# A change to a kernel

A Trainium2 kernel in raw Bass. Each change is traced through the code before it is run; then its result is given, and at the end why.

## The inputs

From the reference program:

~~~python
kernel_name = 'mk_seq_postln_d2_jaxref_r8_1ee4e5'
~~~

The reference program's inputs, by name, type and shape:

~~~text
L0_attn_x: float32 [4, 1024, 128]
L0_attn_W0: float32 [256, 128]
L0_attn_b0: float32 [256]
L0_attn_W1: float32 [256, 128]
L0_attn_b1: float32 [256]
L0_ffn_wg: float32 [8, 128]
L0_ffn_w1: float32 [8, 256, 128]
L0_ffn_w3: float32 [8, 256, 128]
L0_ffn_w2: float32 [8, 128, 256]
L1_attn_Wq: float32 [128, 512]
L1_attn_Wk: float32 [128, 64]
L1_attn_Wv: float32 [128, 64]
L1_attn_Wo: float32 [256, 128]
L1_ffn_gate_w: float32 [8, 128]
L1_ffn_gate_b: float32 [8]
L1_ffn_w1: float32 [8, 128, 256]
L1_ffn_b1: float32 [8, 256]
L1_ffn_w2: float32 [8, 256, 128]
L1_ffn_b2: float32 [8, 128]
~~~

## The kernel

This version passes the check below. Parts that the changes do not touch are left out, as marked.

~~~python
from contextlib import ExitStack
import numpy as np
import concourse.bass as bass
from concourse import mybir
F32 = mybir.dt.float32
F32R = mybir.dt.float32r
ALU = mybir.AluOpType
ACT = mybir.ActivationFunctionType
AX = mybir.AxisListType
P = 128
BATCH = 4
SEQ = 1024
CH = 512
NC = SEQ // CH
NT = SEQ // P
TPC = CH // P
E = 8
HALF = 2
UNITS = NC * E * HALF
LAG = 4
NU, NB, NX = 4, 6, 8
NP = 3
QT = 2
NQ = NT // QT
PAIRS = 5
HEADS, KV, HD = 8, 2, 32
G = HEADS // KV
ROT = HD // 4
RH = ROT // 2
NH = HEADS + KV
QKV = HEADS * HD + 2 * KV * HD
# ... lines 32 to 40 stand in the diff
    return k // NT * (NT - 1) + k % NT
def unit(n):
    c, eh = divmod(n, E * HALF)
    return c, eh, slice(c * CH, (c + 1) * CH)
def woven(main, side, start, every, close=1):
    out, side, due = [], list(side), start
    for n, step in enumerate(main):
        out.append(step)
        if n >= due and side:
            out.append(side.pop(0))
# ... lines 51 to 74 stand in the diff
    out = [("stack", 0), ("stack", 1)] + turns[0] + [("stack", 2)] + turns[1] + [("stack", 3)]
    return out + woven(turns[2] + turns[3], maxima[:MU // 2], 0, 1) + maxima[MU // 2:] + [("row", 0)]
def attention_steps():
    out, m = [], MU
    for k in range(KV * NC * NT):
        gc, t = divmod(k, NT)
        for q in range(4):
            if q % 2 == 0:
                out.append(("scores", k, q // 2))
            elif k >= 1 and q == 1:
                out.append(("values", k - 1))
            elif k >= 1:
                out.append(("sum", k - 1))
            for _ in range((2, 1, 2, 1)[q]):
                if gc < KV * NC - 1 and m < MU * (gc + 2):
                    out.append(("max", m))
                    m += 1
        if gc < KV * NC - 1 and t == NT - 2:
            out.append(("row", gc + 1))
        if gc >= 1 and t < 4:
# ... lines 95 to 106 stand in the diff
    def sb(name, shape, dt=F32, at=None):
        size = int(np.prod(shape[1:])) * 4
# ... lines 109 to 115 left out
    with ctx:
# ... lines 117 to 119 left out
        ps = ctx.enter_context(nc.psum_tensor("ps", [P, 8, CH], F32))
        x_seq = sb("x_seq", [P, SEQ])
        gru_w = sb("gru_w", [P, 2, 2 * P])
        gru_b = sb("gru_b", [P, 2, 2])
        gru_hb = sb("gru_hb", [P, 2, 2])
        route_w = sb("route_w", [P, 2, E])
        route_b = sb("route_b", [P, E])
        up_w = [sb(f"up_w{i}", [P, 2, E * 2 * P], F32R) for i in range(2)]
# ... lines 128 to 130 left out
        down_b = sb("down_b", [2 * E, P])
        qkv_w = sb("qkv_w", [P, QKV])
        ogate_w = sb("ogate_w", [P, HEADS * HD])
        out_w = sb("out_w", [P, KV, P])
# ... lines 135 to 138 left out
        rank = sb("rank", [P, E])
# ... lines 140 to 142 left out
        xT = [sb(f"xT{i}", [P, SEQ]) for i in range(3)]
        xh0, xl0 = sb("xh0", [P, SEQ], F32R), sb("xl0", [P, SEQ], F32R)
        xh2, xl2 = sb("xh2", [P, SEQ], F32R), sb("xl2", [P, SEQ], F32R)
        xh, xl = {0: xh0, 2: xh2}, {0: xl0, 2: xl2}
        resid = sb("resid", [P, SEQ])
        x_tok = sb("x_tok", [P, NT, P])
        out_tok = sb("out_tok", [P, NT, P])
        g_r = sb("g_r", [P, CH], at=where["out_tok"])
# ... lines 151 to 154 left out
        r8 = [sb(f"r8_{i}", [P, NT, E]) for i in range(6)]
        r1 = [sb(f"r1_{i}", [P, NT]) for i in range(6)]
        wstack = sb("wstack", [P, NT, 2 * E], F32R)
        wT = [sb(f"wT{i}", [2 * E, SEQ], F32R) for i in range(2)]
        mpart = sb("mpart", [P, KV, G, NT, NC])
# ... lines 160 to 162 left out
        gT = sb("gT", [P, KV, SEQ])
        rden = sb("rden", [P, TPC, G])
        dsum = sb("dsum", [P, CH])
        val = sb("val", [P, NT, KV * HD])
        qk = sb("qk", [P, NT, NH * HD])
        g_a = sb("g_a", [P, CH], at=where["qk"])
        g_z = sb("g_z", [P, CH], at=where["qk"] + 4 * CH)
        g_s = sb("g_s", [P, CH], at=where["qk"] + 8 * CH)
        hid = sb("hid", [P, SEQ], at=where["qk"] + 12 * CH)
        kT = sb("kT", [3 * HD + 1, KV, SEQ], F32R)
        region = where["kT"]
        qT = sb("qT", [3 * HD + 1, KV * NC, G, CH], F32R)
# ... lines 175 to 183 left out
        e_hh = sb("e_hh", [P, NX, CH], F32R, at=region + 4 * CH * (1 + NU + NB))
        e_hl = sb("e_hl", [P, NX, CH], F32R, at=region + 4 * CH * (1 + NU + NB + NX))
# ... lines 186 to 196 stand in the diff
        names = [f"norm{i}_{x}" for i in range(4) for x in ("in", "turned", "var", "rstd", "done", "back")]
        names += [f"{x}{i}_made" for i in range(3) for x in ("xh", "xT", "xl")]
        names += [f"route{i}_{x}" for i in range(2) for x in ("mm", "logit", "exp", "weight", "turned", "wT")]
# ... lines 200 to 207 stand in the diff
        turn_sems = range(s[names[0]].num, s[names[-1]].num + 1)
        assert len(turn_sems) == len(names)
        raws = [("up0", up_w[0]), ("gate_up", gate_up_w), ("down0", down_w[0]),
                ("up1", up_w[1]), ("down1", down_w[1])]
        PAIR_ORDER = (PAIRS - 1,) + tuple(range(PAIRS - 1))
        def headT(pair, q):
# ... lines 214 to 224 stand in the diff
                return ordinal(m // MU) * MU + m % MU
            max_bank, before = {}, {}
# ... lines 227 to 244 left out
            with nc.Block() as block:
                @block.tensor
                def _(pe):
                    def mm3(to, w, k, xhi, xlo, start=True, stop=True):
                        cols = slice(k * P, (k + 1) * P)
                        pe.matmul(to, w[:, 0, cols], xhi, start=start, stop=False)
# ... lines 251 to 285 stand in the diff
                        pe.wait_ge(s[f"norm{i}_done"], c + 1)
# ... lines 287 to 308 stand in the diff
                        c, eh, tok = unit(n)
                        m = n // HALF
# ... lines 311 to 317 stand in the diff
                            pe.wait_ge(s[f"norm{1 + 2 * i}_in"], c)
# ... lines 319 to 333 stand in the diff
                            pe.wait_ge(s["pv_read"], KV * NC)
                        if n < UNITS:
                            c, eh, tok = unit(n)
                            if n % HALF == 0:
                                spread(0, n)
                            if n >= 2:
                                pe.wait_ge(s["mix0_h"], n - 1)
                            mm3(ps[:, 2 * (n % 2)], up_w[0], eh, xh0[:, tok], xl0[:, tok])
                            mm3(ps[:, 2 * (n % 2) + 1], gate_up_w, eh, xh0[:, tok], xl0[:, tok])\
                                .then_inc(s["mix0_mm"], 1)
# ... lines 344 to 385 stand in the diff
                            for t in range(QT):
                                mm = pe.transpose(ps[0:3 * HD, HEADB + n % 4, (j * QT + t) * P:(j * QT + t + 1) * P],
                                                  stack[:, q % 2, t, 2 * pair + j].bitcast(F32), ident[:])
                        mm.then_inc(s["heads_turned"], 1)
                    def max_(m):
                        g, j, t, c = max_unit(m)
                        n = max_ordinal(m)
                        if m == 0:
                            pe.wait_ge(s["headT_made"], NQ // NC * PAIRS)
                        if m == MU // NC:
                            pe.wait_ge(s["headT_made"], (NQ - 1) * PAIRS + 1)
                        if before[m]:
                            pe.wait_ge(s["max_red"], before[m])
                        if inverted[m]:
# ... lines 400 to 406 stand in the diff
                        pe.wait_ge(s["max_neg"], ordinal(gc) + 1)
                        pe.transpose(ps[0:G * TPC, MAXB, 0:P], mneg[:, gc], ident[:]).then_inc(s["mrow_turned"], 1)
                    def scores(k, p):
                        gc, t = divmod(k, NT)
                        if t == 0 and p == 0 and gc >= 1:
                            pe.wait_ge(s["mrow_placed"], 16 * (ordinal(gc) + 1))
                        for j in (2 * p, 2 * p + 1):
# ... lines 414 to 424 stand in the diff
                        for j in range(G):
                            mm = pe.matmul(ps[j * HD:(j + 1) * HD, OB], val[:, t, g * HD:(g + 1) * HD],
                                           prob[k % NP][:, j], start=t == 0, stop=t == NT - 1)
                        mm.then_inc(s["pv_mm"], 1)
# ... lines 429 to 439 left out
                    def invert(gc):
# ... lines 441 to 443 left out
                        mm.then_inc(s["den_turned"], 1)
                    def gated(gc):
                        pe.wait_ge(s["rden_made"], gc + 1)
                        for t in range(TPC):
                            for j in range(G):
                                mm = pe.matmul(ps[j * HD:(j + 1) * HD, DB[gc], t * P:(t + 1) * P],
# ... lines 450 to 460 stand in the diff
                               weights=weights, mix0=mix0, mix1=mix1, qkv=qkv, ogate=ogate, turn_heads=turn_heads,
                               max=max_, row=row, scores=scores, values=values, denominators=denominators,
                               invert=invert, gated=gated, project_out=project_out)
# ... lines 464 to 467 left out
                def _(act):
                    def split(n):
# ... lines 470 to 498 stand in the diff
                        if n >= NX:
                            act.wait_ge(s[f"mix{i}_down"], n - NX + 1)
                        act.activation(e_hh[:, n % NX], e_h[:, n % NB], ACT.Copy).then_inc(s[f"mix{i}_hi"], 1)
# ... lines 502 to 509 left out
                    def mix1(n):
                        if n == 0 and experts0:
                            act.wait_ge(s["mix0_down"], UNITS)
                        if n < UNITS:
                            eh = n % (E * HALF)
                            act.wait_ge(s["mix1_mm"], n + 1)
# ... lines 516 to 518 left out
                               .then_inc(s["mix1_act"], 1)
# ... lines 520 to 533 stand in the diff
                        act.wait_ge(s["rope_done"], q + 1)
                        if q >= 2:
                            act.wait_ge(s["heads_turned"], PAIRS * (q - 1))
                        x = qk[:, q * QT:(q + 1) * QT].rearrange("p t (h f) -> p t h f", f=HD)
                        act.activation(stack[:, q % 2, :, :, 0:HD], x, ACT.Copy).then_inc(s["stack_act"], 1)
# ... lines 539 to 567 left out
                def _(vec):
# ... lines 569 to 574 left out
                    def then(ins):
                        marked(ins)
                        last_marked()
                    def split(n):
                        vec.wait_ge(s["hi_made"], n + 1)
                        w = raws[n][1]
# ... lines 581 to 593 stand in the diff
                            marked(vec.scalar_tensor_tensor(g_s[:], g_s[:], 0.5, g_r[:], ALU.add, ALU.add))
# ... lines 595 to 602 left out
                        else:
# ... lines 604 to 606 left out
                            vec.scalar_tensor_tensor(to, to, 0.5, x_seq[:, c * CH:(c + 1) * CH], ALU.mult, ALU.add)\
# ... lines 608 to 614 stand in the diff
                            last = vec.bn_stats(stats[:, t], tile[t % TPC])
                        then(last)
                        for t in ts:
                            last = vec.bn_aggr(mv[:, t], stats[:, t])
                        then(last)
                        vec.tensor_scalar(var_eps[:, cs], mv[:, cs, 1], EPS, None, ALU.add)\
# ... lines 621 to 627 stand in the diff
                                                     ALU.subtract, ALU.mult)
                        last.then_inc(s[f"norm{i}_done"], 1)
                    def norm_back(i, c):
                        if i == 1:
# ... lines 632 to 656 stand in the diff
                            then(vec.tensor_tensor(eq, eq, ranks, ALU.mult))
# ... lines 658 to 664 stand in the diff
                            return
                        last_marked()
                        if part == 1:
                            first_of(pr, m1, oh1)
                        elif part == 2:
                            then(vec.scalar_tensor_tensor(ex, oh1, -2.0, pr, ALU.mult, ALU.add))
                            first_of(ex, m2, oh2)
                        elif part == 3:
                            then(vec.tensor_tensor(oh1, oh1, oh2, ALU.add))
                            marked(vec.tensor_tensor(pr, pr, oh1, ALU.mult))
                            if i == 0:
                                last_marked()
                                then(vec.tensor_tensor(sm, m1, m2, ALU.add))
                                then(vec.reciprocal(tmp, sm))
# ... lines 679 to 687 stand in the diff
                        if eh == E * HALF - 1:
                            if i == 0 and ("norm_turn", 2) in held:
                                vec.wait_ge(s["norm2_turned"], NC)
# ... lines 691 to 697 stand in the diff
                            vec.wait_ge(s["mix0_act"], n + 1)
# ... lines 699 to 701 left out
                            vec.tensor_tensor(e_h[:, n % NB], e_t[:], ps[:, 2 * (n % 2) + 1], ALU.mult)\
                               .then_inc(s["mix0_h"], 1)
# ... lines 704 to 706 left out
                    def mix1(n):
# ... lines 708 to 715 left out
                        if n >= LAG:
# ... lines 717 to 723 stand in the diff
                            vec.wait_ge(s["heads_turned"], PAIRS * (q - 1))
# ... lines 725 to 734 left out
                        vec.tensor_tensor(x2, x2c, x1s, ALU.add).then_inc(s["rope_done"], 1)
# ... lines 736 to 741 left out
                        vec.tensor_tensor(to[:, :, ks, 2 * HD:3 * HD], x[:, :, ks], hi[:, :, ks], ALU.subtract)\
                           .then_inc(s["stack_vec"], 1)
                    def max_(m):
                        g, j, t, c = max_unit(m)
                        vec.wait_ge(s["max_mm"], max_ordinal(m) + 1)
                        vec.tensor_reduce(mpart[:, g, j, t, c:c + 1], ps[:, max_bank[m]], AX.X, ALU.max)\
# ... lines 748 to 756 stand in the diff
                    def sum_(k):
# ... lines 758 to 765 left out
                        to = psum[1][:, 1]
# ... lines 767 to 773 stand in the diff
                    def invert(gc):
                        vec.wait_ge(s["den_turned"], gc + 1)
# ... lines 776 to 782 stand in the diff
                        vec.tensor_tensor(to, to, ps[:, DB[gc]], ALU.mult).then_inc(s["att_made"], 1)
# ... lines 784 to 790 stand in the diff
                               max=max_, row=row, sum=sum_, take_out=take_out, invert=invert,
                               gated=gated, project_out=project_out)
# ... lines 793 to 870 left out
        with nc.Block() as block:
# ... lines 872 to 890 left out
            def _(pool):
# ... lines 892 to 896 left out
                pool.affine_select(out=pick_f[:], in_=pick_f[:], compare_op=ALU.not_equal, fill=1.0,
                                   base=0, pattern=[[-1, E]], channel_multiplier=1).then_inc(const_made, 1)
# ... lines 899 to 916 stand in the diff
    split = lambda a: np.ascontiguousarray(a.astype(np.float32).reshape(NT, P, RH).transpose(1, 0, 2))
# ... lines 918 to 942 left out
def kernel(**inputs):
# ... lines 944 to 947 left out
    ins = {k: nc.dram_tensor(f"in_{k}", v.shape, mybir.dt.from_np(v.dtype), kind="ExternalInput").ap()
# ... lines 949 to 953 left out
~~~

## The check

Each version is built for the chip and then run in the instruction-level simulator with its race detector on. The run must end, and the outputs must be finite and agree with the reference within bounds. A version can fail by a data race, a semaphore race, a deadlock, NaN or inf, wrong values, a read of memory that it has not written, or a refusal by the build. The simulator fills memory that was never written with NaN and refuses most reads of bytes that still belong to an earlier tile. The race detector takes semaphore waits and drains, with what follows from them, as order. Queue order serves between TensorE's matmuls and transposes, except in the row-tile case below; on another engine it does not order a compute instruction's write after an earlier compute instruction's read, whatever the distance. It also counts as data races, when nothing orders them, two engines on one PSUM bank and 32-partition quadrant, reads included; two matmuls from different row tiles of one tiling mode into one bank and quadrant; and two Pool instructions in which different Q7 cores both read or both write the same 16 partitions, the cores being counted from each operand's start partition. A wait on an engine's compute instruction covers its earlier compute instructions. Most reads of SBUF or PSUM bytes last written under another tensor's name are refused, padding included.

## Change 1, to the kernel above

~~~diff
--- before.py
+++ after.py
@@ -32,9 +32,13 @@
 MU = G * TPC * NC
 EPS = 1e-5
 SCALE = float(HD) ** -0.5
+PROJ_OPS = TPC + KV
+def group_and_chunk(gc):
+    c, g = divmod(gc, KV)
+    return g, c
 def max_unit(m):
     gc, u = divmod(m, MU)
-    g, qc = divmod(gc, NC)
+    g, qc = group_and_chunk(gc)
     c, jt = divmod(u, G * TPC)
     return g, jt // TPC, qc * TPC + jt % TPC, c
 def summed(k):
@@ -51,24 +55,22 @@
             goes_on = side and side[0][0] in ("state", "choose") and side[0][-1] > 0
             due = n + (close if goes_on else every)
     return out + side
-def recurrence_steps():
+def recurrence_steps(c):
     out = []
-    for k in range(2 * NC):
-        out += [("gate", k), ("hidden", k)] + [("state", k, part) for part in range(4 + k // NC)]
-    return out + [("next_x",)] + norm_steps(0) + route_steps(0)
-def norm_steps(i):
-    out = []
-    for c in range(NC):
-        out += [("norm_turn", i, c), ("norm_apply", i, c)] + [("norm_back", i, c)] * (i < 3)
-    return out
-def route_steps(i):
-    return [("logits", i)] + [("choose", i, part) for part in range(5)] + [("weights", i, c) for c in range(NC)]
+    for k in (2 * c, 2 * c + 1):
+        out += [("gate", k), ("hidden", k)] + [("state", k, part) for part in range(4 + k % 2)]
+    return out + [("next_x",)] * (c == NC - 1) + norm_steps(0, c) + route_steps(0, c)
+def norm_steps(i, c):
+    return [("norm_turn", i, c), ("norm_apply", i, c)] + [("norm_back", i, c)] * (i < 3)
+def route_steps(i, c):
+    return [("logits", i, c)] + [("choose", i, c, part) for part in range(5)] + [("weights", i, c)]
 def first_expert_steps():
     return [("mix0", n) for n in range(UNITS + LAG)]
 def second_expert_steps():
     return [("mix1", n) for n in range(UNITS + LAG)]
-def project_steps():
-    return norm_steps(1) + [("qkv", t) for t in range(NT)] + [("ogate", k) for k in range(KV * NC)]
+def project_steps(c):
+    return norm_steps(1, c) + [("qkv", t) for t in range(c * TPC, (c + 1) * TPC)] \
+        + [("ogate", g, c) for g in range(KV)]
 def head_steps():
     turns = [[("turn_heads", q, n) for n in range(PAIRS)] for q in range(NQ)]
     maxima = [("max", m) for m in range(MU)]
@@ -95,12 +97,13 @@
             out.append((("take_out", "denominators", "invert", "gated")[t], gc - 1))
     last = KV * NC - 1
     return out + [("values", KV * NC * NT - 1), ("sum", KV * NC * NT - 1), ("take_out", last)]
-def join_steps():
+def last_part_steps():
     last = KV * NC - 1
-    return [("denominators", last), ("invert", last), ("gated", last)] + [("project_out", c) for c in range(NC)] \
-        + norm_steps(2) + route_steps(1)
+    return [(name, last) for name in ("denominators", "invert", "gated")]
+def join_steps(c):
+    return [("project_out", c)] + norm_steps(2, c) + route_steps(1, c)
 def last_norm_steps():
-    return norm_steps(3) + [("store", c) for c in range(NC)]
+    return norm_steps(3, 0) + norm_steps(3, 1) + [("store", c) for c in range(NC)]
 def build_network(nc, d, out):
     ctx = ExitStack()
     place = [nc.sbuf_base]
@@ -186,11 +189,7 @@
         assert max(ends) <= nc.sbuf_usable_end, (max(ends), nc.sbuf_usable_end)
         RNN, MAXB, OB, SB0 = 4, 0, 2, 5
         DB = (3,) * (KV * NC - 1) + (7,)
-        NORM_TURN = {0: 4, 1: 7, 2: 7, 3: 7}
-        NORM_BACK = {0: 4, 1: 3, 2: 7}
-        ROUTE = {0: 4, 1: 7}
-        SPREAD, DOWN, OUTB = 4, 6, 7
-        PROJ = (3, 7)
+        SPREAD, DOWN = 4, 6
         HEADB = 2
         const_made, vec_const = sem("const_made"), sem("vec_const")
         small_in, raw_in = sem("small_in"), [sem(f"raw_in{n}") for n in range(5)]
@@ -200,8 +199,8 @@
         names += [f"mix{i}_{x}" for i in range(2) for x in ("mm", "act", "h", "hi", "lo", "down")]
         names += """gate_mm gate_made hidden_mm hidden_made gru_state gru_sum vec_step
             hi_made lo_made
-            qkv_mm qkv_read rope_done stack_act stack_vec heads_turned headT_made
-            ogate_mm ogate_done max_mm max_red max_neg mrow_turned mrow_made mrow_placed
+            proj_mm proj_read rope_done stack_act stack_vec heads_turned headT_made
+            max_mm max_red max_neg mrow_turned mrow_made mrow_placed
             score_mm prob_made pv_mm pv_read pair_summed third_summed fourth_summed den_mm den_read den_turned rden_made
             rden_mm att_made wo_mm out_stored next_in ones_row""".split()
         s = {n: sem(n) for n in names}
@@ -214,11 +213,25 @@
             if pair < G * KV // 2:
                 g, j = divmod(2 * pair, G)
                 c, half = divmod(q, 2)
-                return qT[0:3 * HD, g * NC + c, j:j + 2, half * QT * P:(half + 1) * QT * P]
+                return qT[0:3 * HD, c * KV + g, j:j + 2, half * QT * P:(half + 1) * QT * P]
             return kT[0:3 * HD, :, q * QT * P:(q + 1) * QT * P]
         def turn(steps, b=None, nxt=None):
             held = set(x for st in steps for x in (st[0], st[:2]))
             attention, experts0, experts1 = "scores" in held, "mix0" in held, "mix1" in held
+            first, final = not attention, not experts0
+            x_of = {0: xT[0], 1: xT[1], 2: xT[0 if final else 2]}
+            xh_of, xl_of = ({0: a[0], 2: a[0 if final else 2]} for a in (xh, xl))
+            wT_of = (wT[0], wT[0 if final else 1])
+            def bank(what, c):
+                if what in ("gate", "norm0", "back0", "route0"):
+                    return 7 if first else RNN
+                if what in ("out", "norm2", "back2", "route1"):
+                    return (4, 3)[c] if final else 7
+                return 3 if what == "back1" and not (first and c == 0) else 7
+            def proj_bank(n):
+                return 7 if first and n < PROJ_OPS else (3, 7)[n % 2]
+            def proj_ordinal(t):
+                return t // TPC * PROJ_OPS + t % TPC
             def ordinal(gc):
                 return gc - 1 if gc else (KV * NC - 1 if attention else 0)
             def max_ordinal(m):
@@ -251,35 +264,39 @@
                         pe.matmul(to, w[:, 1, cols], xhi, start=False, stop=False)
                         return pe.matmul(to, w[:, 0, cols], xlo, start=False, stop=stop)
                     def gate(k):
-                        layer, c = divmod(k, NC)
+                        c, layer = divmod(k, 2)
                         if k == 0 and not attention:
                             pe.wait_ge(small_in, SMALL)
                             pe.wait_ge(const_made, 4)
                             pe.wait_ge(vec_const, 3)
                         if k >= 1:
                             pe.wait_ge(s["gru_state"], k)
+                        if layer == 0 and c >= 1:
+                            pe.wait_ge(s["route0_wT"], c)
                         x = (x_seq if layer == 0 else hid)[:, c * CH:(c + 1) * CH]
-                        pe.matmul(ps[:, RNN], gru_w[:, layer, 0:P], x, start=True, stop=True)\
+                        pe.matmul(ps[:, bank("gate", 0)], gru_w[:, layer, 0:P], x, start=True, stop=True)\
                           .then_inc(s["gate_mm"], 1)
                     def hidden(k):
-                        layer, c = divmod(k, NC)
+                        c, layer = divmod(k, 2)
                         pe.wait_ge(s["gate_made"], k + 1)
                         x = (x_seq if layer == 0 else hid)[:, c * CH:(c + 1) * CH]
-                        pe.matmul(ps[:, RNN], gru_w[:, layer, P:2 * P], x, start=True, stop=True)\
+                        pe.matmul(ps[:, bank("gate", 0)], gru_w[:, layer, P:2 * P], x, start=True, stop=True)\
                           .then_inc(s["hidden_mm"], 1)
                     def norm_turn(i, c):
-                        pe.wait_ge(s[f"norm{i}_in"], NC if i in (0, 2) else c + 1)
+                        pe.wait_ge(s[f"norm{i}_in"], c + 1)
                         if c >= 1:
                             pe.wait_ge(s[f"norm{i}_done"], c)
-                            if i in (0, 2):
-                                pe.wait_ge(s[f"xT{i}_made"], c)
+                            if i == 1:
+                                pe.wait_ge(s["proj_read"], c * PROJ_OPS)
                         elif i == 1 and experts1:
                             pe.wait_ge(s["route1_wT"], NC)
+                        elif i == 1:
+                            pe.wait_ge(s["route0_wT"], NC)
                         elif i == 3 and "ogate" in held:
-                            pe.wait_ge(s["ogate_done"], KV * NC)
+                            pe.wait_ge(s["proj_read"], NC * PROJ_OPS)
                         for t in range(TPC):
                             tok = (c * TPC + t) * P
-                            mm = pe.transpose(ps[:, NORM_TURN[i], t * P:(t + 1) * P],
+                            mm = pe.transpose(ps[:, bank(f"norm{i}", c), t * P:(t + 1) * P],
                                               resid[:, tok:tok + P], ident[:])
                         mm.then_inc(s[f"norm{i}_turned"], 1)
                     def norm_back(i, c):
@@ -287,22 +304,19 @@
                         if c >= 1:
                             pe.wait_ge(s[f"xT{i}_made"], c)
                         for t in range(TPC):
-                            mm = pe.transpose(ps[:, NORM_BACK[i], t * P:(t + 1) * P],
+                            mm = pe.transpose(ps[:, bank(f"back{i}", c), t * P:(t + 1) * P],
                                               x_tok[:, c * TPC + t], ident[:])
                         mm.then_inc(s[f"norm{i}_back"], 1)
-                    def logits(i):
-                        x = xT[2 * i]
-                        pe.wait_ge(s[f"xT{2 * i}_made"], NC)
-                        for t in range(NT):
-                            mm = pe.matmul(ps[:, ROUTE[i], t * E:(t + 1) * E], x[:, t * P:(t + 1) * P],
-                                           route_w[:, i], start=True, stop=True)
+                    def logits(i, c):
+                        pe.wait_ge(s[f"xT{2 * i}_made"], c + 1)
+                        for t in range(c * TPC, (c + 1) * TPC):
+                            mm = pe.matmul(ps[:, bank(f"route{i}", c), t * E:(t + 1) * E],
+                                           x_of[2 * i][:, t * P:(t + 1) * P], route_w[:, i], start=True, stop=True)
                         mm.then_inc(s[f"route{i}_mm"], 1)
                     def weights(i, c):
-                        pe.wait_ge(s[f"route{i}_weight"], 1)
-                        if c >= 1:
-                            pe.wait_ge(s[f"route{i}_wT"], c)
+                        pe.wait_ge(s[f"route{i}_weight"], c + 1)
                         for t in range(TPC):
-                            mm = pe.transpose(ps[0:2 * E, ROUTE[i], t * P:(t + 1) * P],
+                            mm = pe.transpose(ps[0:2 * E, bank(f"route{i}", c), t * P:(t + 1) * P],
                                               wstack[:, c * TPC + t].bitcast(F32), ident[:])
                         mm.then_inc(s[f"route{i}_turned"], 1)
                     def spread(i, n):
@@ -311,7 +325,7 @@
                         if m >= 2:
                             pe.wait_ge(s[f"mix{i}_h"], 2 * (m - 1))
                         pe.matmul(ps[:, SPREAD + m % 2], pick[:, eh // HALF:eh // HALF + 1].broadcast_to([2 * E, P]),
-                                  wT[i][:, tok], start=True, stop=True)
+                                  wT_of[i][:, tok], start=True, stop=True)
                     def down(i, n):
                         c, eh, tok = unit(n)
                         if eh == 0 and c >= 1:
@@ -319,15 +333,16 @@
                         if eh == 0 and i == 1:
                             if c == 0 and experts0:
                                 pe.wait_ge(s["norm1_in"], NC)
-                            pe.matmul(ps[:, DOWN], down_b[:], wT[1][:, tok].bitcast(F32), start=True, stop=False)
+                            pe.matmul(ps[:, DOWN], down_b[:], wT_of[1][:, tok].bitcast(F32), start=True, stop=False)
                         pe.wait_ge(s[f"mix{i}_hi"], n + 1)
                         pe.wait_ge(s[f"mix{i}_lo"], n + 1)
                         mm3(ps[:, DOWN], down_w[i], eh, e_hh[:, n % NX], e_hl[:, n % NX],
                             start=i == 0 and eh == 0, stop=eh == E * HALF - 1).then_inc(s[f"mix{i}_down"], 1)
                     def mix0(n):
+                        if n < UNITS and n % (E * HALF) == 0:
+                            pe.wait_ge(s["route0_wT"], unit(n)[0] + 1)
+                            pe.wait_ge(s["xl0_made"], unit(n)[0] + 1)
                         if n == 0:
-                            pe.wait_ge(s["route0_wT"], NC)
-                            pe.wait_ge(s["xl0_made"], NC)
                             if not attention:
                                 pe.wait_ge(s["lo_made"], len(raws))
                         if n == 1 and attention:
@@ -344,42 +359,41 @@
                         if n >= LAG:
                             down(0, n - LAG)
                     def mix1(n):
-                        if n == 0:
-                            pe.wait_ge(s["route1_wT"], NC)
-                            pe.wait_ge(s["xl2_made"], NC)
-                            if experts0:
-                                pe.wait_ge(s["mix0_h"], UNITS)
+                        if n < UNITS and n % (E * HALF) == 0:
+                            pe.wait_ge(s["route1_wT"], unit(n)[0] + 1)
+                            pe.wait_ge(s["xl2_made"], unit(n)[0] + 1)
+                        if n == 0 and experts0:
+                            pe.wait_ge(s["mix0_h"], UNITS)
+                        if n == 2 and final:
+                            pe.wait_ge(s["pv_read"], KV * NC)
                         if n < UNITS:
                             c, eh, tok = unit(n)
                             if n % HALF == 0:
                                 spread(1, n)
                             if n >= 3:
                                 pe.wait_ge(s["mix1_act"], n - 2)
-                            mm3(ps[:, n % 3], up_w[1], eh, xh2[:, tok], xl2[:, tok]).then_inc(s["mix1_mm"], 1)
+                            mm3(ps[:, n % 3], up_w[1], eh, xh_of[2][:, tok], xl_of[2][:, tok]).then_inc(s["mix1_mm"], 1)
                         if n >= LAG:
                             down(1, n - LAG)
                     def qkv(t):
-                        if t == 0:
-                            pe.wait_ge(s["xT1_made"], NC)
-                        if t >= 2:
-                            pe.wait_ge(s["qkv_read"], t - 1)
-                        pe.matmul(ps[:, PROJ[t % 2], 0:QKV], xT[1][:, t * P:(t + 1) * P], qkv_w[:],
-                                  start=True, stop=True).then_inc(s["qkv_mm"], 1)
-                    def ogate(k):
-                        g, c = divmod(k, NC)
-                        if k < 2:
-                            pe.wait_ge(s["qkv_read"], NT - 1 + k)
-                        else:
-                            pe.wait_ge(s["ogate_done"], k - 1)
-                        pe.matmul(ps[:, PROJ[k % 2]], ogate_w[:, g * P:(g + 1) * P],
-                                  xT[1][:, c * CH:(c + 1) * CH], start=True, stop=True).then_inc(s["ogate_mm"], 1)
+                        n = proj_ordinal(t)
+                        if t % TPC == 0:
+                            pe.wait_ge(s["xT1_made"], t // TPC + 1)
+                        project(n, ps[:, proj_bank(n), 0:QKV], xT[1][:, t * P:(t + 1) * P], qkv_w[:])
+                    def project(n, to, lhsT, rhs):
+                        if n % PROJ_OPS:
+                            pe.wait_ge(s["proj_read"], n if proj_bank(n - 1) == proj_bank(n) else n - 1)
+                        pe.matmul(to, lhsT, rhs, start=True, stop=True).then_inc(s["proj_mm"], 1)
+                    def ogate(g, c):
+                        n = c * PROJ_OPS + TPC + g
+                        project(n, ps[:, proj_bank(n)], ogate_w[:, g * P:(g + 1) * P], xT[1][:, c * CH:(c + 1) * CH])
                     def turn_heads(q, turned):
                         n, pair = q * PAIRS + turned, PAIR_ORDER[turned]
                         if turned == 0:
                             pe.wait_ge(s["stack_act"], 2 * (q + 1))
                             pe.wait_ge(s["stack_vec"], q + 1)
                         if n == 0:
-                            pe.wait_ge(s["ogate_done"], KV * NC)
+                            pe.wait_ge(s["proj_read"], NC * PROJ_OPS)
                         if n >= 4:
                             pe.wait_ge(s["headT_made"], n - 3)
                         for j in range(2):
@@ -400,7 +414,7 @@
                             pe.wait_ge(s["att_made"], inverted[m])
                         if m % MU == 0 and ordinal(m // MU) >= 1:
                             pe.wait_ge(s["mrow_made"], ordinal(m // MU))
-                        pe.matmul(ps[:, max_bank[m]], qT[0:3 * HD, g * NC + t // TPC, j, t % TPC * P:(t % TPC + 1) * P],
+                        pe.matmul(ps[:, max_bank[m]], qT[0:3 * HD, m // MU, j, t % TPC * P:(t % TPC + 1) * P],
                                   kT[0:3 * HD, g, c * CH:(c + 1) * CH], start=True, stop=True)\
                           .then_inc(s["max_mm"], 1)
                     def row(gc):
@@ -414,11 +428,11 @@
                             n = k * G + j
                             if n >= 3:
                                 pe.wait_ge(s["prob_made"], n - 2)
-                            pe.matmul(ps[:, SB0 + n % 3], kT[:, gc // NC, t * P:(t + 1) * P], qT[:, gc, j],
+                            pe.matmul(ps[:, SB0 + n % 3], kT[:, group_and_chunk(gc)[0], t * P:(t + 1) * P], qT[:, gc, j],
                                       start=True, stop=True).then_inc(s["score_mm"], 1)
                     def values(k):
                         gc, t = divmod(k, NT)
-                        g = gc // NC
+                        g = group_and_chunk(gc)[0]
                         pe.wait_ge(s["prob_made"], G * (k + 1))
                         if t == 0 and gc >= 1:
                             pe.wait_ge(s["pv_read"], gc)
@@ -450,11 +464,11 @@
                                                rden[:, t, j:j + 1].broadcast_to([P, HD]), ident[:], start=True, stop=True)
                         mm.then_inc(s["rden_mm"], 1)
                     def project_out(c):
-                        pe.wait_ge(s["att_made"], KV * NC)
+                        pe.wait_ge(s["att_made"], KV * (c + 1) if final else KV * NC)
                         if c >= 1:
-                            pe.wait_ge(s["norm2_in"], c)
+                            pe.wait_ge(s["route1_wT"], c)
                         for g in range(KV):
-                            mm = pe.matmul(ps[:, OUTB], out_w[:, g], gT[:, g, c * CH:(c + 1) * CH],
+                            mm = pe.matmul(ps[:, bank("out", c)], out_w[:, g], gT[:, g, c * CH:(c + 1) * CH],
                                            start=g == 0, stop=g == KV - 1)
                         mm.then_inc(s["wo_mm"], 1)
                     own = dict(gate=gate, hidden=hidden, norm_turn=norm_turn, norm_back=norm_back, logits=logits,
@@ -470,29 +484,29 @@
                         act.wait_ge(raw_in[n], 16)
                         act.activation(raws[n][1][:, 0], raw[:, n], ACT.Copy).then_inc(s["hi_made"], 1)
                     def gate(k):
-                        layer = k // NC
+                        layer = k % 2
                         act.wait_ge(s["gate_mm"], k + 1)
-                        act.activation(g_z[:], ps[:, RNN], ACT.Tanh, scale=0.5, bias=gru_hb[:, layer, 0:1])\
+                        act.activation(g_z[:], ps[:, bank("gate", 0)], ACT.Tanh, scale=0.5, bias=gru_hb[:, layer, 0:1])\
                            .then_inc(s["gate_made"], 1)
                     def hidden(k):
-                        layer = k // NC
+                        layer = k % 2
                         act.wait_ge(s["hidden_mm"], k + 1)
-                        act.activation(g_s[:], ps[:, RNN], ACT.Tanh, scale=0.5, bias=gru_hb[:, layer, 1:2])\
+                        act.activation(g_s[:], ps[:, bank("gate", 0)], ACT.Tanh, scale=0.5, bias=gru_hb[:, layer, 1:2])\
                            .then_inc(s["hidden_made"], 1)
                     def norm_back(i, c):
                         tok = slice(c * CH, (c + 1) * CH)
                         act.wait_ge(s[f"norm{i}_back"], c + 1)
                         if i != 1:
-                            act.activation(xh[i][:, tok], ps[:, NORM_BACK[i]], ACT.Copy).then_inc(s[f"xh{i}_made"], 1)
-                        act.activation(xT[i][:, tok], ps[:, NORM_BACK[i]], ACT.Copy).then_inc(s[f"xT{i}_made"], 1)
-                    def choose(i, part):
-                        if part > 0:
-                            return
-                        act.wait_ge(s[f"route{i}_logit"], 1)
-                        act.activation(r8[1][:], r8[0][:], ACT.Exp).then_inc(s[f"route{i}_exp"], 1)
+                            act.activation(xh_of[i][:, tok], ps[:, bank(f"back{i}", c)], ACT.Copy).then_inc(s[f"xh{i}_made"], 1)
+                        act.activation(x_of[i][:, tok], ps[:, bank(f"back{i}", c)], ACT.Copy).then_inc(s[f"xT{i}_made"], 1)
+                    def choose(i, c, part):
+                        if part == 0:
+                            ts = slice(c * TPC, (c + 1) * TPC)
+                            act.wait_ge(s[f"route{i}_logit"], c + 1)
+                            act.activation(r8[1][:, ts], r8[0][:, ts], ACT.Exp).then_inc(s[f"route{i}_exp"], 1)
                     def weights(i, c):
                         act.wait_ge(s[f"route{i}_turned"], c + 1)
-                        act.activation(wT[i][:, c * CH:(c + 1) * CH], ps[0:2 * E, ROUTE[i]], ACT.Copy)\
+                        act.activation(wT_of[i][:, c * CH:(c + 1) * CH], ps[0:2 * E, bank(f"route{i}", c)], ACT.Copy)\
                            .then_inc(s[f"route{i}_wT"], 1)
                     def hi(i, n):
                         act.wait_ge(s[f"mix{i}_h"], n + 1)
@@ -520,14 +534,16 @@
                         if 1 <= n <= UNITS:
                             hi(1, n - 1)
                     def qkv(t):
-                        act.wait_ge(s["qkv_mm"], t + 1)
-                        act.activation(qk[:, t], ps[:, PROJ[t % 2], 0:NH * HD], ACT.Copy)
-                        act.activation(val[:, t], ps[:, PROJ[t % 2], NH * HD:QKV], ACT.Copy).then_inc(s["qkv_read"], 1)
-                    def ogate(k):
-                        g, c = divmod(k, NC)
-                        act.wait_ge(s["ogate_mm"], k + 1)
-                        act.activation(gT[:, g, c * CH:(c + 1) * CH], ps[:, PROJ[k % 2]], ACT.Silu)\
-                           .then_inc(s["ogate_done"], 1)
+                        n = proj_ordinal(t)
+                        act.wait_ge(s["proj_mm"], n + 1)
+                        act.activation(qk[:, t], ps[:, proj_bank(n), 0:NH * HD], ACT.Copy)
+                        act.activation(val[:, t], ps[:, proj_bank(n), NH * HD:QKV], ACT.Copy)\
+                           .then_inc(s["proj_read"], 1)
+                    def ogate(g, c):
+                        n = c * PROJ_OPS + TPC + g
+                        act.wait_ge(s["proj_mm"], n + 1)
+                        act.activation(gT[:, g, c * CH:(c + 1) * CH], ps[:, proj_bank(n)], ACT.Silu)\
+                           .then_inc(s["proj_read"], 1)
                     def stack_(q):
                         if q == 0:
                             act.wait_ge(s["mix1_down" if experts1 else "mix0_down"], UNITS)
@@ -581,13 +597,13 @@
                         vec.tensor_tensor(w[:, 1], raw[:, n], w[:, 0].bitcast(F32), ALU.subtract)\
                            .then_inc(s["lo_made"], 1)
                     def state(k, part):
-                        layer, c = divmod(k, NC)
+                        c, layer = divmod(k, 2)
                         to = (hid if layer == 0 else resid)[:, c * CH:(c + 1) * CH]
                         if part == 0:
                             vec.wait_ge(s["gate_made"], k + 1)
                             vec.tensor_scalar(g_a[:], g_z[:], -0.5, 0.5, ALU.mult, ALU.add)
                             vec.wait_ge(s["hidden_made"], k + 1)
-                            vec.tensor_scalar(g_r[:], ps[:, RNN], gru_b[:, layer, 1:2], 0.0, ALU.add, ALU.max)
+                            vec.tensor_scalar(g_r[:], ps[:, bank("gate", 0)], gru_b[:, layer, 1:2], 0.0, ALU.add, ALU.max)
                             marked(vec.tensor_scalar(g_s[:], g_s[:], 0.0, 0.5, ALU.min, ALU.mult))
                         elif part == 1:
                             last_marked()
@@ -608,7 +624,7 @@
                                .then_inc(s["norm0_in"], 1)
                     def norm_turn(i, c):
                         vec.wait_ge(s[f"norm{i}_turned"], c + 1)
-                        tile = [ps[:, NORM_TURN[i], t * P:(t + 1) * P] for t in range(TPC)]
+                        tile = [ps[:, bank(f"norm{i}", c), t * P:(t + 1) * P] for t in range(TPC)]
                         ts = range(TPC * c, TPC * (c + 1))
                         cs = slice(TPC * c, TPC * (c + 1))
                         for t in ts:
@@ -621,7 +637,7 @@
                            .then_inc(s[f"norm{i}_var"], 1)
                     def norm_apply(i, c):
                         vec.wait_ge(s[f"norm{i}_rstd"], c + 1)
-                        tile = [ps[:, NORM_TURN[i], t * P:(t + 1) * P] for t in range(TPC)]
+                        tile = [ps[:, bank(f"norm{i}", c), t * P:(t + 1) * P] for t in range(TPC)]
                         to = out_tok if i == 3 else x_tok
                         for t in range(TPC * c, TPC * (c + 1)):
                             last = vec.tensor_scalar(to[:, t], tile[t % TPC], mv[:, t, 0:1], rstd[:, t:t + 1],
@@ -632,25 +648,27 @@
                             return
                         tok = slice(c * CH, (c + 1) * CH)
                         vec.wait_ge(s[f"xT{i}_made"], c + 1)
-                        vec.tensor_tensor(xl[i][:, tok], xT[i][:, tok], xh[i][:, tok].bitcast(F32), ALU.subtract)\
+                        vec.tensor_tensor(xl_of[i][:, tok], x_of[i][:, tok], xh_of[i][:, tok].bitcast(F32), ALU.subtract)\
                            .then_inc(s[f"xl{i}_made"], 1)
                     def over(x):
-                        return x.rearrange("p (t e) -> p t e", e=1).broadcast_to([P, NT, E])
-                    def logits(i):
-                        lg, pr, mx = r8[0][:], r8[2][:], r1[0][:]
-                        vec.wait_ge(s[f"route{i}_mm"], 1)
-                        got = ps[:, ROUTE[i], 0:NT * E].rearrange("p (t e) -> p t e", e=E)
+                        return x.rearrange("p (t e) -> p t e", e=1).broadcast_to([P, TPC, E])
+                    def logits(i, c):
+                        ts = slice(c * TPC, (c + 1) * TPC)
+                        lg, pr, mx = r8[0][:, ts], r8[2][:, ts], r1[0][:, ts]
+                        vec.wait_ge(s[f"route{i}_mm"], c + 1)
+                        got = ps[:, bank(f"route{i}", c), c * TPC * E:(c + 1) * TPC * E].rearrange("p (t e) -> p t e", e=E)
                         if i == 0:
                             then(vec.tensor_copy(pr, got))
                         else:
-                            bias = route_b[:].rearrange("p (t e) -> p t e", t=1).broadcast_to([P, NT, E])
+                            bias = route_b[:].rearrange("p (t e) -> p t e", t=1).broadcast_to([P, TPC, E])
                             then(vec.tensor_tensor(pr, got, bias, ALU.add))
                         then(vec.tensor_reduce(mx, pr, AX.X, ALU.max))
                         vec.tensor_tensor(lg, pr, over(mx), ALU.subtract).then_inc(s[f"route{i}_logit"], 1)
-                    def choose(i, part):
-                        ex, pr, eq, oh1, oh2 = (r[:] for r in r8[1:])
-                        sm, m1, v, m2, tmp = (r[:] for r in r1[1:])
-                        ranks = rank[:].rearrange("p (t e) -> p t e", t=1).broadcast_to([P, NT, E])
+                    def choose(i, c, part):
+                        ts = slice(c * TPC, (c + 1) * TPC)
+                        ex, pr, eq, oh1, oh2 = (r[:, ts] for r in r8[1:])
+                        sm, m1, v, m2, tmp = (r[:, ts] for r in r1[1:])
+                        ranks = rank[:].rearrange("p (t e) -> p t e", t=1).broadcast_to([P, TPC, E])
                         def first_of(x, m, oh):
                             then(vec.tensor_reduce(m, x, AX.X, ALU.max))
                             then(vec.tensor_tensor(eq, x, over(m), ALU.is_equal))
@@ -658,7 +676,7 @@
                             then(vec.tensor_reduce(v, eq, AX.X, ALU.max))
                             marked(vec.tensor_tensor(oh, eq, over(v), ALU.is_equal))
                         if part == 0:
-                            vec.wait_ge(s[f"route{i}_exp"], 1)
+                            vec.wait_ge(s[f"route{i}_exp"], c + 1)
                             then(vec.tensor_reduce(sm, ex, AX.X, ALU.add))
                             then(vec.reciprocal(tmp, sm))
                             marked(vec.tensor_tensor(pr, ex, over(tmp), ALU.mult))
@@ -679,9 +697,9 @@
                                 marked(vec.tensor_tensor(pr, pr, over(tmp), ALU.mult))
                         else:
                             if i == 1 and ("logits", 0) in held:
-                                vec.wait_ge(s["route0_turned"], NC)
-                            then(vec.tensor_copy(wstack[:, :, 0:E], pr))
-                            vec.tensor_tensor(wstack[:, :, E:2 * E], pr, wstack[:, :, 0:E].bitcast(F32),
+                                vec.wait_ge(s["route0_turned"], c + 1)
+                            then(vec.tensor_copy(wstack[:, ts, 0:E], pr))
+                            vec.tensor_tensor(wstack[:, ts, E:2 * E], pr, wstack[:, ts, 0:E].bitcast(F32),
                                               ALU.subtract).then_inc(s[f"route{i}_weight"], 1)
                     def add_down(i, n):
                         c, eh, tok = unit(n)
@@ -691,7 +709,7 @@
                             if i == 1 and ("norm_turn", 1) in held:
                                 vec.wait_ge(s["norm1_turned"], NC)
                             vec.wait_ge(s[f"mix{i}_down"], n + 1)
-                            vec.tensor_tensor(resid[:, tok], xT[2 * i][:, tok], ps[:, DOWN], ALU.add)\
+                            vec.tensor_tensor(resid[:, tok], x_of[2 * i][:, tok], ps[:, DOWN], ALU.add)\
                                .then_inc(s[f"norm{1 + 2 * i}_in"], 1)
                     def mix0(n):
                         if n < UNITS:
@@ -717,7 +735,7 @@
                             add_down(1, n - LAG)
                     def stack_(q):
                         cs = slice(q * QT, (q + 1) * QT)
-                        vec.wait_ge(s["qkv_read"], QT * (q + 1))
+                        vec.wait_ge(s["proj_read"], proj_ordinal(QT * (q + 1) - 1) + 1)
                         if q == 0:
                             vec.wait_ge(s["mix1_down" if experts1 else "mix0_down"], UNITS)
                         if q >= 2:
@@ -748,9 +766,10 @@
                            .then_inc(s["max_red"], 1)
                     def row(gc):
                         n = ordinal(gc)
+                        g, c = group_and_chunk(gc)
                         vec.wait_ge(s["max_red"], (n + 1) * MU)
                         vec.tensor_reduce(mneg[:, gc].rearrange("p (j t) -> p j t", j=G),
-                                          mpart[:, gc // NC, :, gc % NC * TPC:(gc % NC + 1) * TPC],
+                                          mpart[:, g, :, c * TPC:(c + 1) * TPC],
                                           AX.X, ALU.max, negate=True).then_inc(s["max_neg"], 1)
                         vec.wait_ge(s["mrow_turned"], n + 1)
                         vec.tensor_copy(mrow[:, gc], ps[0:G * TPC, MAXB, 0:P]).then_inc(s["mrow_made"], 1)
@@ -767,7 +786,7 @@
                         vec.tensor_tensor(to, to if t >= 2 else prob[(k - 1) % NP][:, 3], prob[k % NP][:, 3], ALU.add)\
                            .then_inc(s["fourth_summed"], 1)
                     def take_out(gc):
-                        g, c = divmod(gc, NC)
+                        g, c = group_and_chunk(gc)
                         to = gT[:, g, c * CH:(c + 1) * CH]
                         vec.wait_ge(s["pv_mm"], NT * (gc + 1))
                         vec.tensor_tensor(to, to, ps[:, OB], ALU.mult).then_inc(s["pv_read"], 1)
@@ -776,7 +795,7 @@
                         one_of_head = ps[:, DB[gc]].rearrange("p (t j f) -> p t j f", t=TPC, j=G)[:, :, :, 0]
                         vec.reciprocal(rden[:], one_of_head).then_inc(s["rden_made"], 1)
                     def gated(gc):
-                        g, c = divmod(gc, NC)
+                        g, c = group_and_chunk(gc)
                         to = gT[:, g, c * CH:(c + 1) * CH]
                         vec.wait_ge(s["rden_mm"], gc + 1)
                         vec.wait_ge(s["pv_read"], gc + 1)
@@ -784,7 +803,7 @@
                     def project_out(c):
                         tok = slice(c * CH, (c + 1) * CH)
                         vec.wait_ge(s["wo_mm"], c + 1)
-                        vec.tensor_tensor(resid[:, tok], xT[1][:, tok], ps[:, OUTB], ALU.add)\
+                        vec.tensor_tensor(resid[:, tok], xT[1][:, tok], ps[:, bank("out", c)], ALU.add)\
                            .then_inc(s["norm2_in"], 1)
                     own = dict(split=split, state=state, norm_turn=norm_turn, norm_apply=norm_apply,
                                norm_back=norm_back, logits=logits, choose=choose, mix0=mix0, mix1=mix1, stack=stack_,
@@ -899,18 +918,27 @@
                 pool.wait_ge(const_made, 3)
                 pool.affine_select(out=pick_f[:], in_=pick_f[:], compare_op=ALU.not_equal, fill=1.0,
                                    base=-E, pattern=[[-1, E]], channel_multiplier=1).then_inc(const_made, 1)
+        G0, G1 = (recurrence_steps(c) for c in range(NC))
+        P0, P1 = (project_steps(c) for c in range(NC))
+        J0, J1 = (join_steps(c) for c in range(NC))
+        experts, half = first_expert_steps(), UNITS // NC
         splits = [("split", n) for n in range(len(raws))]
-        side = woven(recurrence_steps(), splits, 2, 2)
-        turn(side + first_expert_steps() + project_steps() + head_steps(), nxt=1)
+        turn(woven(G0, splits, 2, 2)
+             + woven(experts[:half], G1, 0, 1)
+             + woven(experts[half:], P0, LAG, 1)
+             + P1 + head_steps(), nxt=1)
         clear()
-        beside_c = woven(attention_steps(), recurrence_steps(), 24, 8)
-        beside_d = woven(first_expert_steps(), join_steps(), 2, 2)
-        beside_e = woven(second_expert_steps(), project_steps(), 0, 2)
+        beside_c = woven(attention_steps(), G0 + G1, 24, 7)
+        beside_d = woven(experts, last_part_steps() + J0 + J1, 2, 2)
+        beside_e = woven(second_expert_steps(), P0 + P1, 0, 2)
         beside_h = woven(head_steps(), last_norm_steps(), 3, 3)
         with nc.Fori(0, BATCH - 1) as b:
             turn(beside_c + beside_d + beside_e + beside_h, b=b, nxt=(b + 2) % BATCH)
             clear()
-        turn(attention_steps() + join_steps() + second_expert_steps() + last_norm_steps(), b=BATCH - 1)
+        steps = attention_steps()
+        through = steps.index(("gated", KV - 1)) + 1
+        turn(woven(steps, J0, through, 4) + woven(second_expert_steps(), last_part_steps() + J1, 0, 1)
+             + last_norm_steps(), b=BATCH - 1)
 def rotary_table():
     inv = (1.0 / np.float32(10000.0) ** (np.arange(0, ROT, 2, dtype=np.float32) / np.float32(ROT)))
     freqs = np.arange(SEQ, dtype=np.float32)[:, None] * inv.astype(np.float32)[None, :]
~~~

### Trace

1. The diff, in order.
 - Helpers: `group_and_chunk` makes gc chunk-major. `PROJ_OPS` = 4+2 = 6.
 - Step lists: recurrence, norm, route and project become per chunk. `join_steps` splits into `last_part_steps()` and `join_steps(c)`.
 - Banks: fixed NORM/ROUTE/PROJ/OUTB give way to `bank(what, c)` and `proj_bank(n)`. The `final` turn maps x, xh, xl of index 2 to index 0, and wT of index 1 to wT[0].
 - Semaphores: qkv/ogate ones merge into `proj_mm`, `proj_read`.
 - PE, ACT, Vector: gate order (c, layer); norm_turn, logits, weights, mix0, mix1, project_out waits per chunk; r8, r1, wstack sliced by `ts`.
 - Assembly: first, loop and final turns woven anew.

2. Gate order. k = 0,1,2,3 now gives (c,layer) = (0,0),(0,1),(1,0),(1,1). Layer 1 of chunk c reads `hid` of chunk c, written by k-1, and `gru_state` ≥ k covers it. The part count `4 + k % 2` gives layer 1 its fifth part. The lines with Vector's `gru_state` wait are left out. `norm0_in` rises once per chunk, matching `c + 1`.

3. First turn, bank 7: can G1 collide with the experts? mix0 uses banks 0–3, 4–5 and 6, so 7 is free of them. Within it: gate(2) waits `route0_wT` ≥ 1, the last ACT read of chunk 0. norm_turn waits `norm0_in`, norm_back waits `norm0_done`, logits waits `xT0_made` ≥ c+1, weights waits `route0_weight` ≥ c+1. Each reader is closed before the next write.

4. First turn, order. UNITS = 32, half = 16. G1 has 24 steps: 16 land between mix0(0..15), 8 after, all ahead of mix0(16), which waits `route0_wT` ≥ 2. P0 starts after mix0(20); `norm1_in` = 1 comes from add_down(0,15) in mix0(19). `("norm_turn", 2)` is not held in this turn, so add_down has no norm2 wait. Nothing blocks.

5. Projection banks. First turn, n = 0..5 all in bank 7, each waiting `proj_read` ≥ n. n = 6 goes to bank 3 behind `xT1_made` ≥ 2 (back1 of chunk 1 is in bank 3); n = 7 to bank 7, waiting `proj_read` ≥ 6, with its earlier norm1 reader closed by `norm1_done`. In the loop n = 1 waits ≥ 0, which always holds; bank 7 there was read by norm_apply before `norm1_done`. Sound.

6. Loop: mix0(0) waits only `route0_wT` ≥ 1 yet spread writes bank 4, which ACT reads for chunk 1's weights. Is that open? attention_steps has 126+96+3+12+3 = 240 entries. G0+G1 start at 24; with gaps of 7 and closes of 1, G0 ends at 112 and weights(0,1) sits after entry 214. Later scores and values(31) make PE wait `prob_made` up to 128, raised by ACT instructions after that copy. That wait covers it.

7. Loop, beside_d: `woven(experts, last_part_steps() + J0 + J1, 2, 2)`. Placement by main index, running `due`:
 - denominators 2, invert 4, gated 6
 - project_out(0) 8, norm_turn(2,0) 10, norm_apply 12, norm_back 14
 - logits(1,0) 16, choose part 0 at 18, parts 1–4 at 19, 20, 21, 22 (close = 1)
 - weights(1,0) 24
 - project_out(1) 26, norm_turn(2,1) 28.

8. What does Vector wait on by then? Unchanged `add_down`: `if eh == E * HALF - 1:` then `if i == 0 and ("norm_turn", 2) in held: vec.wait_ge(s["norm2_turned"], NC)`. unit(15) gives c = 0, eh = 15, so this is met in mix0(19), as n - LAG = 15. `held` includes `st[:2]`, so `("norm_turn", 2)` is present. Vector therefore stops at mix0(19) until `norm2_turned` = 2.

9. Who raises it to 2? PE in norm_turn(2,1), placed after mix0(28). That first needs `pe.wait_ge(s["norm2_in"], c + 1)`, i.e. ≥ 2. The second `norm2_in` increment is Vector's own project_out(1), `.then_inc(s["norm2_in"], 1)`, placed after mix0(26), behind the blocked wait. Vector's queue is strict FIFO, so it cannot pass. At that moment `norm2_turned` is 1, from norm_turn(2,0) at 10. The cycle is Vector mix0(19) → PE norm_turn(2,1) → Vector project_out(1) → Vector mix0(19). PE itself also stalls soon, since its mix0 waits `mix0_h` ≥ n-1.

10. Was the old placement different? Old join: 2, 4, 6, project_out at 8 and 10, norm_turn(2,0) 12, apply 14, back 16, norm_turn(2,1) 18. That is one step ahead of mix0(19), so the same wait was satisfied. The route steps of chunk 0 now sit in front and push it to 28. The Vector mix0 line calling add_down is left out, but the PE counterpart `down(0, n - LAG)` and mix1's `add_down(1, n - LAG)` show the lag. Even at its latest useful place it must precede norm1 work, and the c = 0 result is needed by PE down(0,16) in mix0(20) through `norm1_in` ≥ 1, itself ahead of 26.

11. The twin wait in beside_e: `norm1_turned` ≥ 2 at mix1(19). P0+P1 at 0, 2, 4, 6, ..., 16 for nine steps, then norm_turn(1,1) at 18. This one is in time.

12. Final turn. J0 in bank 4, J1 in bank 3, last part in bank 7, mix1 in 0–2 and 4–6. The 14 side steps end after mix1(13), before mix1(16) needs `route1_wT` ≥ 2. mix1(2) waits `pv_read` ≥ 4 before bank 2. No fault found, though it is not reached.

13. Weighing: the first turn traces clean. In the first loop trip, the Vector wait for `norm2_turned` ≥ 2 precedes, on its own queue, the increment that PE needs to supply it. This holds on every schedule. The forecast is a deadlock.

Verdict before the run: it deadlocks (chance of passing: 4 in 100).

### Result

The version deadlocked.

~~~text
DeadlockException: Deadlock detected!
simulate(): machine quiescent with 5 timeline(s) still parked — deadlock:
  Core 0: DVE waits for PE, PE waits for DVE.
  The program has branches, so an instruction said to be still to come may never run.
  Core 0: DVE is stuck at I-5396 (EventSemaphore, just before kernel.py:712): norm2_turned (Sem121) is 1 and must be >= 2. PE I-2852 (Matmult, kernel.py:299) adds 1 on each pass of its loop, and PE is stuck in that loop at I-2992; 3 more instructions would add to it.
  Core 0: PE is stuck at I-2992 (EventSemaphore, just before kernel.py:263): norm1_in (Sem114) is 0 and must be >= 1. DVE I-5397 (TensorTensor, kernel.py:712) would add 1, but comes 1 instruction after I-5396, where DVE is stuck; 1 more instruction would add to it.
  Core 0: SP is stuck at I-8981 (FusedRegOps, just before kernel.py:869): norm3_done (Sem130) is 0 and must be >= 1. DVE I-5740 (TensorScalarPtr, kernel.py:643) would add 1, but comes 224 instructions after I-5396, where DVE is stuck; 3 more instructions would add to it.
  Core 0: ACT is stuck at I-4394 (EventSemaphore, just before kernel.py:521): mix0_mm (Sem153) is 21 and must be >= 22. PE I-2700 (Matmult, kernel.py:265) adds 1 on each pass of its loop, and PE is stuck in that loop at I-2992; 31 more instructions would add to it.
  Core 0: PL is stuck at I-6076 (EventSemaphore, just before kernel.py:838): mix0_hi (Sem156) is 20 and must be >= 21. ACT I-4279 (Activation, kernel.py:515) adds 1 on each pass of its loop, and ACT is stuck in that loop at I-4394; 31 more instructions would add to it.
~~~

## Trying a fix

Steps 8 and 9 found it: DVE I-5396 is `add_down`'s `norm2_turned` ≥ 2, reached at 1. The write covers only chunk c of `resid`, so the wait needs c + 1. The twin `norm1_turned` wait, in time only by placement, gets the same bound.

~~~diff
--- before.py
+++ after.py
@@ -706,7 +706,7 @@
                         if eh == E * HALF - 1:
                             if i == 0 and ("norm_turn", 2) in held:
-                                vec.wait_ge(s["norm2_turned"], NC)
+                                vec.wait_ge(s["norm2_turned"], c + 1)
                             if i == 1 and ("norm_turn", 1) in held:
-                                vec.wait_ge(s["norm1_turned"], NC)
+                                vec.wait_ge(s["norm1_turned"], c + 1)
                             vec.wait_ge(s[f"mix{i}_down"], n + 1)
                             vec.tensor_tensor(resid[:, tok], x_of[2 * i][:, tok], ps[:, DOWN], ALU.add)\
~~~

Chunk 0 now needs one `norm2_turned`, given after `mix0(10)`; chunk 1 needs two at `mix0(35)`, given after `mix0(28)`. Each count still covers the transposes that read the overwritten half of `resid`, so no race opens there. The weaker wait removes no other order, as Vector's own `norm_turn` makes the same waits. The risk left is a second fault in the loop's tail or the final turn, or in left-out lines such as `next_x`; a pass is likelier. Chance of passing: 85 in 100.

The patched version passed the check.

The pass confirms that the fault is gone and nothing behind it fails; the patched version was not run on a chip. The patch cures, giving up no overlap and no part of the change. Vector's own `norm_turn` has already made both waits, after mix0(10) and mix0(28), so they now guard against another placement and hold nothing back. The `norm1_turned` line was not tested alone and is not proven to be needed.

## Why change 1 failed

The deciding rule comes from the code and the message: an increment behind a wait on the same queue cannot arrive until that wait is met, so the wait must not depend on it. Before the change the same `NC` wait was protected by placement, with norm_turn(2,1) after mix0(18). A chip would hang too (not run): the waits are real, the Trainium skill's PSUM page calls VectorE's queue strict FIFO, and its TensorE page keeps matmuls in program order.

The trace in hindsight. Steps 7 to 9 decided it: placements 10, 26 and 28 recount correctly, as does the semaphore's count of 1 against 2.

Step 9 is wrong about where PE stops: "PE itself also stalls soon, since its mix0 waits `mix0_h` ≥ n-1". mix0(20) needs `mix0_h` ≥ 19 and passed it; the stop is `norm1_in` ≥ 1 in down(0,16), behind the `eh == 0 and c >= 1` branch. So its cycle through "PE norm_turn(2,1) → Vector project_out(1)" is not the one reached, since PE never got to norm_turn(2,1). The cycle reached is shorter: Vector's wait stands before the add that raises `norm1_in`. Step 10 names that semaphore without joining it to the cycle.

Step 10 infers the left-out Vector call to add_down from the lag; the message bears it out. The patched version's pass agrees with steps 5, 11 and 12 on the parts that the first run never reached.

To carry over. When steps of a woven schedule are reordered per chunk, recompute where each increment lands against every unchanged wait for a total such as `NC`, and check that the waiting queue does not itself hold, behind the wait, an increment needed to reach it.
